# A change to a kernel

A Trainium2 kernel in Tile. Each change is traced through the code before it is run; then its result is given, and at the end why.

## The reference

~~~python
import numpy as np
import jax
import jax.numpy as jnp
def _softmax(x, axis=-1):
    return jax.nn.softmax(x, axis=axis)
def _gelu(x):
    return jax.nn.gelu(x, approximate=True)
def _silu(x):
    return jax.nn.silu(x)
def _sigmoid(x):
    return jax.nn.sigmoid(x)
def _layernorm(x, axis=-1, eps=1e-5):
    m = jnp.mean(x, axis=axis, keepdims=True)
    v = jnp.var(x, axis=axis, keepdims=True)
    return (x - m) / jnp.sqrt(v + eps)
def _scatter_add(tgt, idx, src, axis=0):
    return tgt.at[idx].add(src)
def _segment_sum(src, seg, n):
    return jax.ops.segment_sum(src, seg, n)
kernel_name = 'mk_adj_resnorm_d2_adj_128_c1771d'
def setup_inputs(seed: int = 0):
    np.random.seed(seed)
    _w = jnp.asarray
    def _rec_inputs():
        import jax
        import jax.numpy as jnp
        _gk = jax.random.key(seed)
        x = -0.0005207 + 1.001 * jax.random.normal(jax.random.fold_in(_gk, 1), (8, 2048, 128), jnp.float32)
        _a = jax.random.bernoulli(jax.random.fold_in(_gk, 2), 0.00195312, (2048, 2048))
        _a = jnp.logical_or(_a, jnp.swapaxes(_a, -1, -2))
        _a = jnp.logical_or(_a, jnp.eye(2048, dtype=bool))
        _af = _a.astype(jnp.float32)
        _af = _af * jax.random.uniform(jax.random.fold_in(_gk, 3), (2048, 2048), jnp.float32, 0.05, 5.22011)
        adj = _af
        return x, adj
    x, adj = _rec_inputs()
    def _L0_gnn_setup():
        import jax, jax.numpy as jnp
        import numpy as np
        B, N, D, OUT = (8, 2048, 128, 128)
        key = jax.random.key(seed)
        k1, k2, k3, k4, k5, k6 = jax.random.split(key, 6)
        stdv = 1.0 / np.sqrt(OUT)
        inputs = jax.random.normal(k1, (B, N, D), dtype=jnp.float32)
        relation = jax.random.normal(k2, (N, N), dtype=jnp.float32)
        gl = 1.0 / np.sqrt(2 * D + 1)
        g_w = jax.random.uniform(k3, (2 * D + 1,), minval=-gl, maxval=gl, dtype=jnp.float32)
        g_b = jax.random.uniform(k4, (), minval=-gl, maxval=gl, dtype=jnp.float32)
        weight = jax.random.uniform(k5, (D, OUT), minval=-stdv, maxval=stdv, dtype=jnp.float32)
        bias = jax.random.uniform(k6, (OUT,), minval=-stdv, maxval=stdv, dtype=jnp.float32)
        return {'inputs': inputs, 'relation': relation, 'g_w': g_w, 'g_b': g_b, 'weight': weight, 'bias': bias}
    _L0_gnn_all = _L0_gnn_setup()
    _L0_gnn_in = {k: v for k, v in _L0_gnn_all.items() if k in ('g_w', 'g_b', 'weight', 'bias', )}
    del _L0_gnn_all
    def _L1_gnn_setup():
        import jax, jax.numpy as jnp
        import numpy as np
        B, N, F_IN, F_OUT, ORDERS = (32, 2048, 128, 128, 2)
        NUM_MATRICES = 2 * ORDERS + 1
        def _cheb_hops(x0, A, orders):
            hops = []
            x1 = jnp.einsum('bnf,nw->bwf', x0, A)
            hops.append(x1)
            xk_1, xk_2 = (x1, x0)
            for _ in range(2, orders + 1):
                x2 = 2.0 * jnp.einsum('bnf,nw->bwf', xk_1, A) - xk_2
                hops.append(x2)
                xk_1, xk_2 = (x2, xk_1)
            return hops
        key = jax.random.key(seed)
        k1, k2, k3, k4, k5 = jax.random.split(key, 5)
        X = jax.random.normal(k1, (B, N, F_IN), dtype=jnp.float32)
        A1 = jax.random.uniform(k2, (N, N), dtype=jnp.float32) * (2.0 / N)
        A2 = jax.random.uniform(k3, (N, N), dtype=jnp.float32) * (2.0 / N)
        stdv = 1.0 / np.sqrt(F_OUT)
        Theta1 = jax.random.uniform(k4, (F_IN * NUM_MATRICES, F_OUT), dtype=jnp.float32, minval=-stdv, maxval=stdv)
        bias = jax.random.uniform(k5, (F_OUT,), dtype=jnp.float32, minval=-stdv, maxval=stdv)
        return {'X': X, 'A1': A1, 'A2': A2, 'Theta1': Theta1, 'bias': bias}
    _L1_gnn_all = _L1_gnn_setup()
    _L1_gnn_in = {k: v for k, v in _L1_gnn_all.items() if k in ('Theta1', 'bias', )}
    del _L1_gnn_all
    return {
        "x": x,
        "adj": adj,
        "L0_gnn_g_w": _L0_gnn_in["g_w"],
        "L0_gnn_g_b": _L0_gnn_in["g_b"],
        "L0_gnn_weight": _L0_gnn_in["weight"],
        "L0_gnn_bias": _L0_gnn_in["bias"],
        "L1_gnn_Theta1": _L1_gnn_in["Theta1"],
        "L1_gnn_bias": _L1_gnn_in["bias"],
    }
def reference(x, adj, L0_gnn_g_w, L0_gnn_g_b, L0_gnn_weight, L0_gnn_bias, L1_gnn_Theta1, L1_gnn_bias):
    import jax
    import jax.numpy as jnp
    def _L0_gnn_ref(inputs, relation, g_w, g_b, weight, bias):
        import jax, jax.numpy as jnp
        import numpy as np
        B, N, D, OUT = (8, 2048, 128, 128)
        b, n, d = inputs.shape
        w_j = g_w[:d]
        w_i = g_w[d:2 * d]
        w_r = g_w[2 * d]
        sj = inputs @ w_j
        si = inputs @ w_i
        res = si[:, :, None] + sj[:, None, :] + relation[None] * w_r + g_b
        agg = jnp.einsum('bij,bjd->bid', res, inputs)
        return agg @ weight + bias
    def _L1_gnn_ref(X, A1, A2, Theta1, bias):
        import jax, jax.numpy as jnp
        import numpy as np
        B, N, F_IN, F_OUT, ORDERS = (32, 2048, 128, 128, 2)
        NUM_MATRICES = 2 * ORDERS + 1
        def _cheb_hops(x0, A, orders):
            hops = []
            x1 = jnp.einsum('bnf,nw->bwf', x0, A)
            hops.append(x1)
            xk_1, xk_2 = (x1, x0)
            for _ in range(2, orders + 1):
                x2 = 2.0 * jnp.einsum('bnf,nw->bwf', xk_1, A) - xk_2
                hops.append(x2)
                xk_1, xk_2 = (x2, xk_1)
            return hops
        xs = [X] + _cheb_hops(X, A1, ORDERS) + _cheb_hops(X, A2, ORDERS)
        x = jnp.stack(xs, axis=2)
        b, n = (X.shape[0], X.shape[1])
        x = x.reshape(b, n, -1)
        out = jax.nn.relu(x @ Theta1 + bias)
        return out
    x = _layernorm(x + _L0_gnn_ref(x, adj, L0_gnn_g_w, L0_gnn_g_b, L0_gnn_weight, L0_gnn_bias), axis=-1)
    x = _layernorm(x + _L1_gnn_ref(x, adj, adj, L1_gnn_Theta1, L1_gnn_bias), axis=-1)
    return x
~~~

## The kernel

This version passes the check below. Lines that stand in the diff are not repeated here, as marked.

~~~python
from contextlib import ExitStack
import concourse.bass as bass
import concourse.tile as tile
from concourse import mybir
from concourse.masks import make_identity
from concourse._compat import with_exitstack
F32 = mybir.dt.float32
I32 = mybir.dt.int32
AF = mybir.ActivationFunctionType
ALU = mybir.AluOpType
AX = mybir.AxisListType
EPS = 1e-5
@with_exitstack
def kernel_body(
    ctx: ExitStack,
    tc: tile.TileContext,
    x: bass.AP,
    adj: bass.AP,
    g_w: bass.AP,
    g_b: bass.AP,
    weight: bass.AP,
    bias0: bass.AP,
    theta: bass.AP,
    bias1: bass.AP,
    out: bass.AP,
):
    nc = tc.nc
    P = 128
    B, N, D = x.shape
    NC = N // P
    NG = NC // 4
    HB = B // 2
    BD = B * D
    TW = 64
    NW = N // TW
    KL = 4
    ND = 6
# ... lines 38 to 55 stand in the diff
    rct = keep.tile([P, NW - 2 * ND, KL, TW], F32, name="rct")
    idx = keep.tile([P, KL * NW], I32, name="idx")
    idr = keep.tile([P, KL * NW], I32, name="idr")
    idt = keep.tile([P, KL * NW], I32, name="idt")
# ... lines 60 to 65 stand in the diff
        return w8.tile(shape, F32, name=name, tag="w8")
    def flat(t):
        return t.rearrange("p b f -> p (b f)")
    ident = const.tile([P, P], F32)
    make_identity(nc, ident)
    w_sb = const.tile([P, D], F32)
    nc.scalar.dma_start(out=w_sb, in_=weight)
    wr = const.tile([P, 1], F32)
    nc.scalar.dma_start(out=wr, in_=g_w[2 * D:2 * D + 1][None, :].to_broadcast([P, 1]))
    gb = const.tile([P, 1], F32)
    nc.scalar.dma_start(out=gb, in_=g_b[None, :].to_broadcast([P, 1]))
    wx = const.tile([P, D + 2], F32)
    with nc.allow_non_contiguous_dma(reason="two columns of 128 numbers"):
        nc.scalar.dma_start(out=wx[:, D:D + 2], in_=g_w[0:2 * D].rearrange("(t p) -> p t", p=P))
    b0row = const.tile([1, D], F32)
    nc.scalar.dma_start(out=b0row, in_=bias0[None, :])
    b1bc = const.tile([P, 1, D], F32)
    nc.scalar.dma_start(out=b1bc[:, 0, :], in_=bias1[None, :].to_broadcast([P, D]))
    th = const.tile([P, 5, D], F32)
    nc.scalar.dma_start(out=th, in_=theta.rearrange("(m p) f -> p m f", p=P))
    nc.vector.tensor_scalar(wx[:, 0:D], w_sb, wr, None, op0=ALU.mult)
    nc.vector.tensor_add(th[:, 4, :], th[:, 2, :], th[:, 4, :])
    nc.vector.tensor_sub(th[:, 2, :], th[:, 0, :], th[:, 4, :])
    nc.vector.tensor_add(th[:, 0, :], th[:, 4, :], th[:, 4, :])
    nc.vector.tensor_add(th[:, 1, :], th[:, 1, :], th[:, 3, :])
    epst = const.tile([P, 1], F32)
    nc.vector.memset(epst, EPS)
    e8 = const.tile([1, B + 1], F32)
    nc.vector.memset(e8, 0.0)
    nc.vector.memset(e8[:, B:B + 1], 1.0)
    ones = const.tile([P, P], F32)
    nc.vector.memset(ones, 1.0)
    zero = const.tile([P, NW], F32)
    nc.vector.memset(zero, 0.0)
    sel = const.tile([P, 32], F32)
    nc.vector.tensor_add(sel, ident[:, 0:32], ident[:, 32:64])
    nc.vector.tensor_add(sel, sel, ident[:, 64:96])
    nc.vector.tensor_add(sel, sel, ident[:, 96:128])
    numi = const.tile([P, NC], I32)
    nc.gpsimd.iota(numi, pattern=[[P, NC]], base=1, channel_multiplier=1)
    num = const.tile([P, NC], F32)
    nc.vector.tensor_copy(num, numi)
    coli = const.tile([P, KL, NC, 2], I32)
    nc.gpsimd.iota(coli, pattern=[[0, KL], [1, NC], [0, 2]], base=0, channel_multiplier=0)
    col = const.tile([P, KL, NC, 2], F32)
    nc.vector.tensor_copy(col, coli)
    lti = const.tile([P, P], I32)
    nc.gpsimd.iota(lti, pattern=[[1, P]], base=1, channel_multiplier=0)
    lt = const.tile([P, P], F32)
    nc.vector.tensor_copy(lt, lti)
    nc.vector.tensor_scalar(lt, lt, num[:, 0:1], None, op0=ALU.is_ge)
    si = const.tile([P, NC, B + 1], F32)
    nc.vector.memset(si, 1.0)
    flip = [0]
    def evict(dst, src, dve=None):
        flip[0] ^= 1
        if flip[0] if dve is None else dve:
            nc.vector.tensor_copy(dst, src)
        else:
            nc.scalar.copy(dst, src)
    def transpose4(srcs, name, t=None, dve=None):
        pt = p_tr.tile([P, 4, P], F32, name=f"pt_{name}", tag="pt")
        for i, s in enumerate(srcs):
            nc.tensor.transpose(pt[:, i, :], s, ident)
        if t is None:
            t = trp.tile([P, 4, P], F32, name=f"tr_{name}", tag="tr")
        evict(t, pt, dve)
        return t
    def batches_t(src, name, dve=None):
        return [
            transpose4([src[:, h * HB + i, :] for i in range(4)], f"{name}_{h}", dve=dve)
            for h in range(2)
        ]
    def layernorm(z, name):
        st = small.tile([P, 4, B], F32, name=f"st_{name}", tag="st")
        nc.vector.tensor_reduce(st[:, 0], z, AX.X, ALU.add)
        nc.vector.tensor_scalar(st[:, 1], st[:, 0], 1.0 / D, None, op0=ALU.mult)
        nc.vector.tensor_sub(z, z, st[:, 1][:, :, None].to_broadcast([P, B, D]))
        for h in range(2):
            hs = slice(h * HB, (h + 1) * HB)
            sq = small.tile([P, HB, D], F32, name=f"sq_{name}_{h}", tag="sq", bufs=1)
            nc.scalar.activation(sq, z[:, hs, :], AF.Square)
            nc.vector.tensor_reduce(st[:, 2, hs], sq, AX.X, ALU.add)
        nc.scalar.activation(st[:, 3], st[:, 2], AF.Sqrt, bias=epst, scale=1.0 / D)
        rs = small.tile([P, B], F32, name=f"rs_{name}", tag="rs")
        nc.vector.reciprocal(rs, st[:, 3])
        nc.vector.tensor_mul(z, z, rs[:, :, None].to_broadcast([P, B, D]))
    def load_x(c, name, q):
# ... lines 154 to 172 stand in the diff
    def column_sums(c0, xs):
        for h in range(2):
            for j in range(4):
                nc.tensor.matmul(
                    pcs[h][32 * j:32 * j + 32], s1[:, c0 + j, h, :],
                    xs[c0 + j][:, h * HB:(h + 1) * HB, :],
                    start=(c0 == 0), stop=(c0 == NC - 4), skip_group_check=True,
                    tile_position=(0, 32 * j),
                )
# ... lines 182 to 228 stand in the diff
    cs4 = rows4("cs4")
    for h in range(2):
        evict(cs4[:, h * HB:(h + 1) * HB, :], pcs[h])
    pcq = p_tr.tile([P, B, 2], F32, name="pcq", tag="pt")
    for b in range(B):
        nc.tensor.matmul(
            pcq[:, b, :], cs4[:, b, :], sel[:, 0:2 + b % HB:1 + b % HB], start=True, stop=True
        )
    nc.vector.tensor_copy(lq[:, 0:(B - 1) * (B + 2) + 1:B + 2], pcq[:, :, 0])
    nc.vector.tensor_copy(lq3[:, :, B], pcq[:, :, 1])
    ub = const.tile([B + 1, B, D], F32)
    for h in range(2):
        pu = p_sm.tile([B + 1, HB, D], F32, name=f"pu{h}", tag="sm")
        for i in range(HB):
# ... lines 243 to 334 stand in the diff
    nc.vector.tensor_scalar(
        rown, pl[:, 0:P], 0.0, float(PAD + 1), op0=ALU.is_equal, op1=ALU.mult
    )
    nc.vector.scalar_tensor_tensor(rown, pl[:, 0:P], -1.0, rown, op0=ALU.add, op1=ALU.add)
    nc.vector.tensor_copy(idx, rown)
    col2 = col.rearrange("p k c t -> p (k c t)")
    colt = const.tile([P, KL * NW], F32)
    row2 = const.tile([P, KL * NW], F32)
    nc.vector.tensor_scalar(row2, col2, float(ND), float(PAD), op0=ALU.is_lt, op1=ALU.mult)
    nc.vector.scalar_tensor_tensor(colt, col2, -float(ND), row2, op0=ALU.add, op1=ALU.add)
    nc.vector.scalar_tensor_tensor(row2, colt, float(N), rown, op0=ALU.mult, op1=ALU.add)
    nc.vector.tensor_copy(idt, row2)
    nc.vector.scalar_tensor_tensor(row2, rown, float(NC), col2, op0=ALU.mult, op1=ALU.add)
    nc.vector.tensor_copy(idr, row2)
    miss = const.tile([P, 2], F32)
    nc.vector.tensor_reduce(miss[:, 0:1], mk2, AX.X, ALU.add)
    nc.vector.tensor_reduce(miss[:, 1:2], has, AX.X, ALU.add)
    nc.vector.tensor_sub(miss[:, 0:1], miss[:, 0:1], miss[:, 1:2])
    nc.tensor.matmul(
        pl[0:1, P:P + 1], miss[:, 0:1], ones[:, 0:1], start=True, stop=True, skip_group_check=True
    )
    nc.vector.tensor_scalar(over, pl[0:1, P:P + 1], 0.5, None, op0=ALU.is_gt)
    def gather(out, src, ids, k, w, rows):
        nc.gpsimd.indirect_dma_start(
            out=out, out_offset=None, in_=src,
            in_offset=bass.IndirectOffsetOnAxis(ap=ids[:, k * NW + w:k * NW + w + 1], axis=0),
# ... lines 361 to 550 stand in the diff
]
_OUTS = [((8, 2048, 128), "float32")]
def kernel(**inputs):
    import numpy as _np
    import concourse.bacc as _bacc
    import concourse.tile as _tile
    from concourse import mybir as _mybir
    from concourse.bass_utils import run_bass_kernel_spmd as _run
    nc = _bacc.Bacc("TRN2", target_bir_lowering=False, num_devices=1)
    arrays, args = {}, []
    for name in _INS:
        a = _np.atleast_1d(_np.ascontiguousarray(inputs[name]))
        arrays[f"in_{name}_dram"] = a
        args.append(nc.dram_tensor(f"in_{name}_dram", a.shape, _mybir.dt.from_np(a.dtype), kind="ExternalInput").ap())
    for i, (shape, dtype) in enumerate(_OUTS):
        dt = _mybir.dt.from_np(_np.dtype(dtype))
        args.append(nc.dram_tensor(f"out_{i}_dram", shape, dt, kind="ExternalOutput").ap())
    with _tile.TileContext(nc) as tc:
        kernel_body(tc, *args)
    r = _run(nc, [arrays], core_ids=[0])
    got = tuple(r.results[0][f"out_{i}_dram"] for i in range(len(_OUTS)))
    return got[0]
~~~

## The check

Each version is built for the chip and then run in the instruction-level simulator with its race detector on. The run must end, and the outputs must be finite and agree with the reference within bounds. A version can fail by a data race, a semaphore race, a deadlock, NaN or inf, wrong values, a read of memory that it has not written, or a refusal by the build. The simulator fills memory that was never written with NaN and refuses most reads of bytes that still belong to an earlier tile. Tile gives a tile its slot at its first write; tiles of one tag take their slots in the order in which the code first writes them, while other ready work may be reordered; a deadlock over slots is found when the kernel is built.

## Change 1, to the kernel above

~~~diff
--- before.py
+++ after.py
@@ -38,18 +38,20 @@
     PAD = 40000
     assert D == P and B == 8 and NW == 32
     y0_d = nc.dram_tensor("y0_d", (N, BD), F32).ap()
-    rt_d = nc.dram_tensor("rt_d", (NC - ND, N, P), F32).ap()
+    rr_d = nc.dram_tensor("rr_d", (NC - ND, N, 2, P), F32).ap()
     u_d = nc.dram_tensor("u_d", (N, BD), F32).ap()
     y_d = nc.dram_tensor("y_d", (N, BD), F32).ap()
+    xt_d = nc.dram_tensor("xt_d", (ND, P, BD), F32).ap()
     x1_d = nc.dram_tensor("x1_d", (N, BD), F32).ap()
     const = ctx.enter_context(tc.tile_pool(name="const", bufs=1))
     keep = ctx.enter_context(tc.tile_pool(name="keep", bufs=1))
     ypool = ctx.enter_context(tc.tile_pool(name="ypool", bufs=1))
-    w4 = ctx.enter_context(tc.tile_pool(name="w4", bufs=7))
+    w4 = ctx.enter_context(tc.tile_pool(name="w4", bufs=5))
+    stg = ctx.enter_context(tc.tile_pool(name="stg", bufs=2))
     w8 = ctx.enter_context(tc.tile_pool(name="w8", bufs=4))
     trp = ctx.enter_context(tc.tile_pool(name="trp", bufs=3))
     small = ctx.enter_context(tc.tile_pool(name="small", bufs=2))
-    p_acc = ctx.enter_context(tc.tile_pool(name="p_acc", bufs=4, space=bass.MemoryType.PSUM))
+    p_acc = ctx.enter_context(tc.tile_pool(name="p_acc", bufs=1, space=bass.MemoryType.PSUM))
     p_tr = ctx.enter_context(tc.tile_pool(name="p_tr", bufs=2, space=bass.MemoryType.PSUM))
     p_sm = ctx.enter_context(tc.tile_pool(name="p_sm", bufs=2, space=bass.MemoryType.PSUM))
     rc = keep.tile([P, NW, KL, TW], F32, name="rc")
@@ -60,6 +62,7 @@
     has = keep.tile([P, KL * NW], F32, name="has")
     over = keep.tile([1, 1], I32, name="over")
     Y = [ypool.tile([P, B, D], F32, name=f"Y{c}", tag=f"Y{c}") for c in range(NC)]
+    bank = [p_acc.tile([P, HB, D], F32, name=f"acc{n}", tag=f"acc{n}") for n in range(4)]
     def rows4(name):
         return w4.tile([P, B, D], F32, name=name, tag="w4")
     def rows8(name, shape):
@@ -154,19 +157,25 @@
         t = rows4(f"{name}{c}")
         q.dma_start(out=t, in_=x[:, c * P:(c + 1) * P, :].rearrange("b p f -> p b f"))
         return t
-    def load_rows(c, name):
-        a = rows8(f"{name}{c}", [P, N])
+    def load_rows(c, name, a=None):
+        if a is None:
+            a = rows8(f"{name}{c}", [P, N])
         nc.sync.dma_start(out=a, in_=adj[c * P:(c + 1) * P, :])
         return a
-    def transpose_rows(c, a, dve):
-        at = rows8(f"at{c}", [P, NC, P])
+    def transpose_rows(c, a, dve, at=None):
+        if at is None:
+            at = rows8(f"at{c}", [P, NC, P])
         for g in range(NG):
             transpose4(
                 [a[:, (4 * g + i) * P:(4 * g + i + 1) * P] for i in range(4)], f"a{c}_{g}",
                 at[:, 4 * g:4 * g + 4, :], dve,
             )
         return at
-    s1 = rows8("s1", [P, NC, 2, 32])
+    rc2 = rc.rearrange("p w k f -> p (w k f)")
+    rct2 = rct.rearrange("p w k f -> p (w k f)")
+    ams = [rc2[:, n * N:(n + 1) * N] for n in range(3)]
+    ats = [rct2[:, n * N:(n + 1) * N].rearrange("p (c i) -> p c i", i=P) for n in range(2)]
+    s1 = rct2[:, 2 * N:2 * N + NC * 64].rearrange("p (c h m) -> p c h m", h=2, m=32)
     nc.vector.memset(s1, 0.0)
     nc.vector.memset(s1[:, :, :, 0:1], 1.0)
     pcs = [p_sm.tile([P, HB, D], F32, name=f"pcs{h}", tag="sm") for h in range(2)]
@@ -182,47 +191,147 @@
     mk = const.tile([P, NC, NW], F32)
     mkt = const.tile([P, NC, NW], F32)
     nc.vector.memset(mkt[:, :, 0:2 * ND], 0.0)
-    def mask_rows(c):
-        a = load_rows(c, "am")
+    NA = 3
+    first_at = {}
+    def mask_rows(n, c):
+        a = load_rows(c, "am", ams[n % 3])
         nc.vector.tensor_reduce(
             mk[:, c, :], a.rearrange("p (w f) -> p w f", f=TW), AX.X, ALU.max,
             apply_absolute_value=True,
         )
-        if c == 0:
-            return transpose_rows(c, a, False)
+        if c < NA:
+            first_at[c] = transpose_rows(c, a, False)
         if c >= ND:
-            at = transpose_rows(c, a, False)
+            at = transpose_rows(c, a, False, ats[c % 2])
             nc.vector.tensor_reduce(
                 mkt[:, :, 2 * c:2 * c + 2], at.rearrange("p j (t f) -> p j t f", f=TW), AX.X,
                 ALU.max, apply_absolute_value=True,
             )
-            nc.scalar.dma_start(out=rt_d[c - ND].rearrange("(j p) i -> p j i", p=P), in_=at)
-    at0 = None
-    xs = {0: load_x(0, "x", nc.sync)}
-    xts = batches_t(xs[0], "x0", False)
-    for c in range(NC):
-        nxt = None
-        if c + 1 < NC:
-            xs[c + 1] = load_x(c + 1, "x", nc.sync)
-            nxt = batches_t(xs[c + 1], f"x{c + 1}", False)
+            nc.scalar.dma_start(
+                out=rr_d[c - ND, :, 0, :].rearrange("(j p) i -> p j i", p=P), in_=at
+            )
+    xs = {}
+    acc0 = bank[0:2]
+    def y_chunk(c):
+        xs[c] = load_x(c, "x", nc.sync)
+        xt = batches_t(xs[c], f"x{c}", False)
         for b in range(0, B, 2):
-            py = p_acc.tile([P, 2, 256], F32, name=f"py{c}_{b}", tag="acc")
+            py = bank[2 + b // 2 % 2].rearrange("p b f -> p (b f)").rearrange(
+                "p (i f) -> p i f", i=2
+            )
             for i in range(2):
                 nc.tensor.matmul(
-                    py[:, i, 0:D + 2], xts[b // HB][:, (b + i) % HB, :], wx,
+                    py[:, i, 0:D + 2], xt[b // HB][:, (b + i) % HB, :], wx,
                     start=True, stop=True,
                 )
-            evict(Y[c][:, b:b + 2, :], py[:, :, 0:D])
+            nc.scalar.copy(Y[c][:, b:b + 2, :], py[:, :, 0:D])
             nc.vector.tensor_scalar(
                 s1[:, c, b // HB, 1 + b % HB:3 + b % HB], py[:, :, D], gb, None, op0=ALU.add
             )
             nc.scalar.copy(si[:, c, b:b + 2], py[:, :, D + 1])
-        if c % 4 == 0 and c:
-            column_sums(c - 4, xs)
-        made = mask_rows((ND + c) % NC)
-        at0 = made if made is not None else at0
-        xts = nxt
-    column_sums(NC - 4, xs)
+        for h in range(2):
+            nc.tensor.matmul(
+                acc0[h], first_at[0][:, c, :], Y[c][:, h * HB:(h + 1) * HB, :],
+                start=(c == 0), stop=False, skip_group_check=True,
+            )
+        if c % 4 == 3:
+            column_sums(c - 3, xs)
+    order = list(range(NA)) + list(range(ND, NC)) + list(range(NA, ND))
+    for n, c in enumerate(order):
+        mask_rows(n, c)
+        if n % 2 == 0:
+            y_chunk(n // 2)
+    def si_t(c):
+        pst = p_tr.tile([B + 1, P], F32, name=f"pst{c}", tag="pt")
+        nc.tensor.transpose(pst, si[:, c, :], ident)
+        sit = small.tile([B + 1, P], F32, name=f"sit{c}", tag="sit")
+        nc.scalar.copy(sit, pst)
+        return sit
+    par = [0]
+    def acc_pair():
+        par[0] ^= 1
+        return bank[2 * par[0]:2 * par[0] + 2]
+    def rank1(c, accs):
+        sit = si_t(c)
+        for h in range(2):
+            nc.tensor.matmul(
+                accs[h], sit, ub[:, h * HB:(h + 1) * HB, :],
+                start=False, stop=(c < ND), skip_group_check=True,
+            )
+    def finish0(c, accs, xr):
+        x1 = rows4(f"z0_{c}")
+        for h in range(2):
+            hs = slice(h * HB, (h + 1) * HB)
+            nc.vector.tensor_add(x1[:, hs, :], accs[h], xr[:, hs, :])
+        layernorm(x1, f"0_{c}")
+        return x1
+    def make_u(c, z, xt):
+        for h in range(2):
+            transpose4([z[:, h * HB + i, :] for i in range(4)], f"p{c}_{h}",
+                       xt[:, h * HB:(h + 1) * HB, :])
+        if c < ND:
+            nc.scalar.dma_start(out=xt_d[c], in_=flat(xt))
+        u = rows4(f"u{c}")
+        for h in range(2):
+            pp = p_sm.tile([P, HB, D], F32, name=f"pp{c}_{h}", tag="sm")
+            for i in range(HB):
+                nc.tensor.matmul(
+                    pp[:, i, :], xt[:, h * HB + i, :], th[:, 0, :], start=True, stop=True
+                )
+            nc.scalar.copy(u[:, h * HB:(h + 1) * HB, :], pp)
+        nc.scalar.dma_start(out=u_d[c * P:(c + 1) * P, :], in_=flat(u))
+    mk2 = mk.rearrange("p c w -> p (c w)")
+    nc.vector.tensor_max(mk, mk, mkt)
+    nc.vector.tensor_scalar(mk, mk, 0.0, None, op0=ALU.is_gt)
+    for t in range(2):
+        nc.vector.memset(mk2[:, t::2 * NC + 2], 0.0)
+    nc.vector.tensor_mul(mkt, mk, num[:, :, None].to_broadcast([P, NC, NW]))
+    rank = p_tr.tile([P, NC, NW], F32, name="rank", tag="pt")
+    nc.tensor.matmul(rank, lt, mk, start=True, stop=False, skip_group_check=True)
+    for c in range(NC - 1):
+        nc.tensor.matmul(
+            rank[:, c + 1:, :], ones, mk[:, c, None, :].to_broadcast([P, NC - 1 - c, NW]),
+            start=False, stop=(c == NC - 2), skip_group_check=True,
+        )
+    LW, LH = 11, 9
+    first = [-1, 2, 6, 9]
+    enc = rc2[:, 3 * N:3 * N + KL * LW * NW].rearrange("p (k c w) -> p k c w", k=KL, c=LW)
+    for k in range(KL):
+        lo, hi = max(first[k], 0), min(first[k] + LW, NC)
+        e = enc[:, k, lo - first[k]:hi - first[k], :]
+        nc.vector.scalar_tensor_tensor(
+            e, rank[:, lo:hi, :], float(P * k), mkt[:, lo:hi, :], op0=ALU.is_gt, op1=ALU.mult
+        )
+        nc.vector.scalar_tensor_tensor(
+            e, rank[:, lo:hi, :], float(P * (k + 1)), e, op0=ALU.is_le, op1=ALU.mult
+        )
+    cand = rc2[:, 0:LW * P].rearrange("p (c n) -> p c n", n=P)
+    for g in range(0, LW, 4):
+        ng = min(4, LW - g)
+        pm = p_tr.tile([P, 4, P], F32, name=f"pm{g}", tag="pt")
+        for i in range(ng):
+            for k in range(KL):
+                nc.tensor.matmul(
+                    pm[NW * k:NW * k + NW, i, :],
+                    enc[:, k, g + i, :] if 0 <= first[k] + g + i < NC else zero, ident,
+                    start=True, stop=True, skip_group_check=True, tile_position=(0, NW * k),
+                )
+        evict(cand[:, g:g + ng, :], pm[:, 0:ng, :], g != 4)
+    lists = const.tile([P, P], F32)
+    def list_round(r):
+        top = lists[:, 8 * r:8 * r + 8]
+        part = cand[:, LW - LH:, :] if r < P // 16 else cand[:, :LH, :]
+        part = part.rearrange("p c n -> p (c n)")
+        nc.vector.max(top, part)
+        nc.vector.match_replace(part, top, part, 0.0)
+    for c in range(NC):
+        if c >= NC // 2:
+            y_chunk(c)
+            for r in range(2):
+                list_round(2 * (c - NC // 2) + r)
+        nc.scalar.dma_start(out=y0_d[c * P:(c + 1) * P, :], in_=flat(Y[c]))
+    for c in range(ND, NC):
+        nc.sync.dma_start(out=rr_d[c - ND, :, 1, :], in_=adj[:, c * P:(c + 1) * P])
     lq = const.tile([P, B * (B + 1)], F32)
     nc.vector.memset(lq, 0.0)
     lq3 = lq.rearrange("p (b m) -> p b m", b=B)
@@ -243,92 +352,7 @@
             nc.tensor.matmul(pu[:, i, :], lq3[:, h * HB + i, :], w_sb, start=True, stop=False)
             nc.tensor.matmul(pu[:, i, :], e8, b0row, start=False, stop=True)
         nc.vector.tensor_copy(ub[:, h * HB:(h + 1) * HB, :], pu)
-    def si_t(c):
-        pst = p_tr.tile([B + 1, P], F32, name=f"pst{c}", tag="pt")
-        nc.tensor.transpose(pst, si[:, c, :], ident)
-        sit = small.tile([B + 1, P], F32, name=f"sit{c}", tag="sit")
-        nc.scalar.copy(sit, pst)
-        return sit
-    def acc_pair(name):
-        return [p_acc.tile([P, HB, D], F32, name=f"{name}_{h}", tag="acc") for h in range(2)]
-    def finish0(c, accs, xr, z=None):
-        x1 = rows4(f"z0_{c}") if z is None else z
-        for h in range(2):
-            hs = slice(h * HB, (h + 1) * HB)
-            nc.vector.tensor_add(x1[:, hs, :], accs[h], xr[:, hs, :])
-        layernorm(x1, f"0_{c}")
-        if z is None:
-            nc.scalar.dma_start(out=x1_d[c * P:(c + 1) * P, :], in_=flat(x1))
-        return x1
-    def make_u(c, z):
-        xt = batches_t(z, f"p{c}")
-        u = rows4(f"u{c}")
-        for h in range(2):
-            pp = p_sm.tile([P, HB, D], F32, name=f"pp{c}_{h}", tag="sm")
-            for i in range(HB):
-                nc.tensor.matmul(pp[:, i, :], xt[h][:, i, :], th[:, 0, :], start=True, stop=True)
-            nc.scalar.copy(u[:, h * HB:(h + 1) * HB, :], pp)
-        nc.scalar.dma_start(out=u_d[c * P:(c + 1) * P, :], in_=flat(u))
-    def dense0(c, at):
-        sit = si_t(c)
-        accs = acc_pair(f"acc0_{c}")
-        for h in range(2):
-            hs = slice(h * HB, (h + 1) * HB)
-            for j in range(NC):
-                nc.tensor.matmul(
-                    accs[h], at[:, j, :], Y[j][:, hs, :], start=(j == 0), stop=False
-                )
-            nc.tensor.matmul(accs[h], sit, ub[:, hs, :], start=False, stop=True)
-        return accs
-    at, xr = at0, load_x(0, "xr", nc.sync)
-    accs = dense0(0, at)
-    mk2 = mk.rearrange("p c w -> p (c w)")
-    nc.vector.tensor_max(mk, mk, mkt)
-    nc.vector.tensor_scalar(mk, mk, 0.0, None, op0=ALU.is_gt)
-    for t in range(2):
-        nc.vector.memset(mk2[:, t::2 * NC + 2], 0.0)
-    nc.vector.tensor_mul(mkt, mk, num[:, :, None].to_broadcast([P, NC, NW]))
-    rank = p_sm.tile([P, NC, NW], F32, name="rank", tag="sm")
-    tc.keep_in_program_order(
-        nc.tensor.matmul(rank, lt, mk, start=True, stop=False, skip_group_check=True)
-    )
-    for c in range(NC - 1):
-        nc.tensor.matmul(
-            rank[:, c + 1:, :], ones, mk[:, c, None, :].to_broadcast([P, NC - 1 - c, NW]),
-            start=False, stop=(c == NC - 2), skip_group_check=True,
-        )
-    LW, LH = 11, 9
-    first = [-1, 2, 6, 9]
-    enc = rows8("enc", [P, KL, LW, NW])
-    for k in range(KL):
-        lo, hi = max(first[k], 0), min(first[k] + LW, NC)
-        e = enc[:, k, lo - first[k]:hi - first[k], :]
-        nc.vector.scalar_tensor_tensor(
-            e, rank[:, lo:hi, :], float(P * k), mkt[:, lo:hi, :], op0=ALU.is_gt, op1=ALU.mult
-        )
-        nc.vector.scalar_tensor_tensor(
-            e, rank[:, lo:hi, :], float(P * (k + 1)), e, op0=ALU.is_le, op1=ALU.mult
-        )
-    cand = rows8("cand", [P, LW, P])
-    for g in range(0, LW, 4):
-        ng = min(4, LW - g)
-        pm = p_sm.tile([P, 4, P], F32, name=f"pm{g}", tag="sm")
-        for i in range(ng):
-            for k in range(KL):
-                nc.tensor.matmul(
-                    pm[NW * k:NW * k + NW, i, :],
-                    enc[:, k, g + i, :] if 0 <= first[k] + g + i < NC else zero, ident,
-                    start=True, stop=True, skip_group_check=True, tile_position=(0, NW * k),
-                )
-        evict(cand[:, g:g + ng, :], pm[:, 0:ng, :], g != 4)
-    lists = const.tile([P, P], F32)
-    for r in range(P // 8):
-        top = lists[:, 8 * r:8 * r + 8]
-        part = cand[:, LW - LH:, :] if r < P // 16 else cand[:, :LH, :]
-        part = part.rearrange("p c n -> p (c n)")
-        nc.vector.max(top, part)
-        nc.vector.match_replace(part, top, part, 0.0)
-    pl = p_sm.tile([P, KL * NW + 1], F32, name="pl", tag="sm")
+    pl = p_tr.tile([P, KL * NW + 1], F32, name="pl", tag="pt")
     nc.tensor.transpose(pl[:, 0:P], lists, ident)
     nc.vector.tensor_scalar(has, pl[:, 0:P], 0.0, None, op0=ALU.is_gt)
     rown = const.tile([P, KL * NW], F32)
@@ -361,190 +385,232 @@
             bounds_check=rows - 1, oob_is_err=False,
         )
     adj128 = adj.rearrange("n (c f) -> (n c) f", f=P)
-    rt128 = rt_d.rearrange("c n f -> (c n) f")
-    def gather_r(c, tr):
-        st = rows4(f"{'t' if tr else 'r'}g{c}")
-        st4 = flat(st).rearrange("p (t k f) -> p t k f", t=2, k=KL)
+    rr128 = rr_d.rearrange("c n m f -> (c n) (m f)")
+    def gather_r(c):
+        m = 2 if c >= ND else 1
+        parts = []
         for t in range(2):
+            w = 2 * c + t
+            if t == 0 or m == 2:
+                st = stg.tile([P, 2 * KL * P], F32, name=f"rg{w}", tag="st")
+            st4 = st.rearrange("p (n k m f) -> p n k m f", n=3 - m, k=KL, m=m)[:, t * (2 - m)]
             for k in range(KL):
                 gather(
-                    st4[:, t, k, :], rt128 if tr else adj128, idt if tr else idr, k, 2 * c + t,
-                    N * (NC - ND) if tr else N * NC,
+                    st4[:, k].rearrange("p m f -> p (m f)"), rr128 if m == 2 else adj128,
+                    idt if m == 2 else idr, k, w, N * (NC - ND) if m == 2 else N * NC,
                 )
-        return c, tr, st4
-    def keep_r(c, tr, st4):
-        for t in range(2):
-            w = 2 * c + t
-            tc.keep_in_program_order(nc.vector.tensor_mul(
-                rct[:, w - 2 * ND] if tr else rc[:, w], st4[:, t, :, TW * t:TW * t + TW],
-                has[:, w::NW][:, :, None].to_broadcast([P, KL, TW]),
-            ))
-    jobs = [(c, True) for c in range(ND, NC)] + [(c, False) for c in range(NC)]
-    for c in range(NC):
-        nc.scalar.dma_start(out=y0_d[c * P:(c + 1) * P, :], in_=flat(Y[c]))
-    pending, waiting = None, []
+            parts.append((w, st4[:, :, :, TW * t:TW * t + TW], m))
+        return parts
+    def keep_r(w, st, m):
+        hw = has[:, w::NW][:, :, None].to_broadcast([P, KL, TW])
+        if m == 2:
+            tc.keep_in_program_order(nc.vector.tensor_mul(rct[:, w - 2 * ND], st[:, :, 0, :], hw))
+        tc.keep_in_program_order(nc.vector.tensor_mul(rc[:, w], st[:, :, m - 1, :], hw))
+    jobs = list(range(ND, NC)) + list(range(ND))
+    waiting = []
+    def next_job():
+        for j in waiting:
+            keep_r(*j)
+        waiting[:] = gather_r(jobs.pop(0)) if jobs else []
+    def keep_xt(c):
+        return rows4(f"xt{c}")
+    pending, accs, xr = None, acc0, load_x(0, "xr", nc.sync)
+    rank1(0, accs)
     for c in range(ND):
-        if c >= 2:
-            for j in waiting:
-                keep_r(*j)
-            waiting = [gather_r(*jobs.pop(0)) for _ in range(2)]
         xr1, at1 = None, None
         if c + 1 < ND:
             xr1 = load_x(c + 1, "xr", nc.sync)
-            at1 = transpose_rows(c + 1, load_rows(c + 1, "ar"), None)
+            at1 = first_at[c + 1] if c + 1 < NA else transpose_rows(
+                c + 1, load_rows(c + 1, "ar"), None
+            )
+        if c >= 2:
+            next_job()
         z = finish0(c, accs, xr)
         if c + 1 < ND:
-            accs = dense0(c + 1, at1)
-        if c >= 2:
-            for j in waiting:
-                keep_r(*j)
-            waiting = [gather_r(*jobs.pop(0)) for _ in range(1 + c % 2)]
+            accs = acc_pair()
+            for j in range(NC):
+                if j == 8 and c >= 1:
+                    next_job()
+                for h in range(2):
+                    nc.tensor.matmul(
+                        accs[h], at1[:, j, :], Y[j][:, h * HB:(h + 1) * HB, :],
+                        start=(j == 0), stop=False, skip_group_check=True,
+                    )
+            rank1(c + 1, accs)
+        if c >= 1:
+            next_job()
         if pending is not None:
             make_u(*pending)
-        pending, xr = (c, z), xr1
-    for j in waiting:
-        keep_r(*j)
-    make_u(*pending)
+        pending, xr = (c, z, rows4(f"xt{c}")), xr1
     def fetch(src, name, out=None):
         t = rows4(name) if out is None else out
         load = nc.sync.dma_start(out=flat(t), in_=src)
         if out is not None:
             tc.keep_in_program_order(load)
         return t
-    def rest0(prod, room):
-        pending = None
+    NG4 = 12
+    G = [flat(y) for y in Y[:NG4]]
+    turn = [0]
+    spare = Y[NG4:]
+    for n in range(4):
+        pair = rows8(f"x1p{n}", [P, 2, B, D])
+        spare += [pair[:, 0], pair[:, 1]]
+    for n in range((NW - 2 * ND) * KL * TW // BD):
+        spare.append(rct2[:, n * BD:(n + 1) * BD].rearrange("p (b f) -> p b f", b=B))
+    x1t = dict(zip(list(range(ND, NC)) + list(range(ND)), spare))
+    own = {}
+    def fetch_own(i, src, c):
+        t = fetch(src[c * P:(c + 1) * P, :], f"own{i}_{c}")
+        r = small.tile([P, P], F32, name=f"rd{i}_{c}", tag="rd", bufs=3)
+        nc.sync.dma_start(
+            out=r, in_=rr_d[c - ND, c * P:(c + 1) * P, 0, :] if i == 0
+            else adj[c * P:(c + 1) * P, c * P:(c + 1) * P],
+        )
+        own[i, c] = t, r
+    def own_rows(i, c, accs, start):
+        t, r = own.pop((i, c))
+        for h in range(2):
+            nc.tensor.matmul(
+                accs[h], r, t[:, h * HB:(h + 1) * HB, :], start=start, stop=False,
+                skip_group_check=True,
+            )
+    def listed_rows(i, src, c, accs, ks):
+        for k in ks:
+            rows = min(first[k] + LW, NC) * P
+            gs = []
+            for t in range(2):
+                g = G[turn[0] % NG4]
+                turn[0] += 1
+                gather(g, src[0:rows, :], idx, k, 2 * c + t, rows)
+                gs.append(g)
+            for h in range(2):
+                for t in range(2):
+                    w = 2 * c + t
+                    nc.tensor.matmul(
+                        accs[h][TW * t:TW * t + TW],
+                        rc[:, w, k, :] if i else rct[:, w - 2 * ND, k, :],
+                        gs[t][:, h * HB * D:(h + 1) * HB * D],
+                        start=False, stop=(k == KL - 1), skip_group_check=True,
+                        tile_position=(0, TW * t),
+                    )
+    with nc.allow_non_contiguous_dma(reason="512-byte rows of a diagonal block"):
         for c in range(ND, NC):
+            fetch_own(0, y0_d, c)
             xr = load_x(c, "xs", nc.sync)
-            sit = si_t(c)
-            accs = prod(c)
+            if c > ND and c % 2 == 1 or not jobs:
+                next_job()
+            accs = acc_pair()
+            own_rows(0, c, accs, True)
+            rank1(c, accs)
+            listed_rows(0, y0_d, c, accs, range(KL))
+            make_u(*pending)
+            z = finish0(c, accs, xr)
+            pending = (c, z, x1t[c])
+        assert not jobs and not waiting
+        for c in range(ND):
+            fetch(xt_d[c], f"xt_{c}", x1t[c])
+        make_u(*pending)
+        def hop(i, src):
+            def begin(c):
+                fetch_own(i, src, c)
+                accs = acc_pair()
+                for h in range(2):
+                    for b in range(HB):
+                        nc.tensor.matmul(
+                            accs[h][:, b, :], x1t[c][:, h * HB + b, :], th[:, i, :],
+                            start=True, stop=False, skip_group_check=True,
+                        )
+                own_rows(i, c, accs, False)
+                return accs
+            def end(c, accs):
+                z = rows4(f"z{i}_{c}")
+                for h in range(2):
+                    hs = slice(h * HB, (h + 1) * HB)
+                    if i == 1:
+                        evict(z[:, hs, :], accs[h], h == 1)
+                        continue
+                    pt = p_tr.tile([P, HB, P], F32, name=f"pt_r{c}_{h}", tag="pt")
+                    for b in range(HB):
+                        nc.tensor.transpose(pt[:, b, :], x1t[c][:, h * HB + b, :], ident)
+                    nc.vector.tensor_add(z[:, hs, :], accs[h], b1bc.to_broadcast([P, HB, D]))
+                    nc.vector.scalar_tensor_tensor(
+                        z[:, hs, :], z[:, hs, :], 0.0, pt, op0=ALU.max, op1=ALU.add
+                    )
+                if i == 1:
+                    nc.scalar.dma_start(out=y_d[c * P:(c + 1) * P, :], in_=flat(z))
+                else:
+                    layernorm(z, f"1_{c}")
+                    nc.scalar.dma_start(
+                        out=out[:, c * P:(c + 1) * P, :].rearrange("b p f -> p b f"), in_=z
+                    )
+            early = [begin(0)]
+            listed_rows(i, src, 0, early[0], (0, 1))
+            early.append(begin(1))
+            listed_rows(i, src, 1, early[1], (0, 1))
+            for c in range(NC):
+                if c < 2:
+                    accs = early[c]
+                    listed_rows(i, src, c, accs, (2, 3))
+                else:
+                    accs = begin(c)
+                    listed_rows(i, src, c, accs, range(KL))
+                end(c, accs)
+        hop(1, u_d)
+        hop(2, y_d)
+    def blocks(name, src, c, tr):
+        accs = acc_pair()
+        for n in range(NC):
+            rows = fetch(src[n * P:(n + 1) * P, :], f"{name}{c}_{n}")
+            r = small.tile([P, P], F32, name=f"r{name}{c}_{n}", tag="rd", bufs=3)
+            i, j = (c, n) if tr else (n, c)
+            nc.sync.dma_start(out=r, in_=adj[i * P:(i + 1) * P, j * P:(j + 1) * P])
+            if tr:
+                pr = p_tr.tile([P, P], F32, name=f"pr{c}_{n}", tag="pt")
+                nc.tensor.transpose(pr, r, ident)
+                nc.vector.tensor_copy(r, pr)
             for h in range(2):
                 nc.tensor.matmul(
-                    accs[h], sit, ub[:, h * HB:(h + 1) * HB, :],
-                    start=False, stop=True, skip_group_check=True,
+                    accs[h], r, rows[:, h * HB:(h + 1) * HB, :],
+                    start=(n == 0), stop=False, skip_group_check=True,
                 )
-            z = finish0(c, accs, xr, room.get(c))
-            if pending is not None:
-                make_u(*pending)
-            pending = (c, z)
-        make_u(*pending)
-    def hop(i, prod, room):
+        return accs
+    many = nc.values_load(over, min_val=0, max_val=1)
+    with tc.If(many == 1), nc.allow_non_contiguous_dma(reason="512-byte rows of a block"):
         for c in range(NC):
-            x1 = room.get(c)
-            if x1 is None or (i == 0 and c < ND):
-                x1 = fetch(x1_d[c * P:(c + 1) * P, :], f"x1_{i}_{c}", x1)
-            xt = batches_t(x1, f"q{i}_{c}", True)
-            accs = prod(c)
-            for h in range(2):
-                for b in range(HB):
-                    nc.tensor.matmul(
-                        accs[h][:, b, :], xt[h][:, b, :], th[:, 1 + i, :],
-                        start=False, stop=(b == HB - 1), skip_group_check=True,
-                    )
-            z = rows4(f"z{i}_{c}")
-            for h in range(2):
-                hs = slice(h * HB, (h + 1) * HB)
-                if i == 0:
-                    nc.scalar.copy(z[:, hs, :], accs[h])
-                else:
+            xr = load_x(c, "xd", nc.sync)
+            accs = blocks("d0", y0_d, c, True)
+            rank1(c, accs)
+            z = finish0(c, accs, xr)
+            nc.scalar.dma_start(out=x1_d[c * P:(c + 1) * P, :], in_=flat(z))
+            make_u(c, z, rows4(f"xtd{c}"))
+        for i, src in ((1, u_d), (2, y_d)):
+            for c in range(NC):
+                x1 = fetch(x1_d[c * P:(c + 1) * P, :], f"x1_{i}_{c}")
+                xt = batches_t(x1, f"q{i}_{c}", True)
+                accs = blocks(f"d{i}", src, c, False)
+                for h in range(2):
+                    for b in range(HB):
+                        nc.tensor.matmul(
+                            accs[h][:, b, :], xt[h][:, b, :], th[:, i, :],
+                            start=False, stop=(b == HB - 1), skip_group_check=True,
+                        )
+                z = rows4(f"zd{i}_{c}")
+                for h in range(2):
+                    hs = slice(h * HB, (h + 1) * HB)
+                    if i == 1:
+                        nc.scalar.copy(z[:, hs, :], accs[h])
+                        continue
                     nc.vector.tensor_add(z[:, hs, :], accs[h], b1bc.to_broadcast([P, HB, D]))
                     nc.vector.scalar_tensor_tensor(
                         z[:, hs, :], z[:, hs, :], 0.0, x1[:, hs, :], op0=ALU.max, op1=ALU.add
                     )
-            if i == 0:
-                nc.scalar.dma_start(out=y_d[c * P:(c + 1) * P, :], in_=flat(z))
-            else:
-                layernorm(z, f"1_{c}")
-                nc.scalar.dma_start(
-                    out=out[:, c * P:(c + 1) * P, :].rearrange("b p f -> p b f"), in_=z
-                )
-    many = nc.values_load(over, min_val=0, max_val=1)
-    with tc.If(many == 0) as cmp:
-        NG4 = 12
-        G = [flat(y) for y in Y[:NG4]]
-        turn = [0]
-        spare = Y[NG4:]
-        for n in range(4):
-            pair = rows8(f"x1p{n}", [P, 2, B, D])
-            spare += [pair[:, 0], pair[:, 1]]
-        room = dict(zip(range(ND, NC), spare))
-        spare = spare[NC - ND:]
-        old = rct.rearrange("p w k f -> p (w k f)")
-        for n in range((NW - 2 * ND) * KL * TW // BD):
-            spare.append(old[:, n * BD:(n + 1) * BD].rearrange("p (b f) -> p b f", b=B))
-        room1 = dict(room)
-        room1.update(zip(range(ND), spare))
-        def sparse(i, src, tr, when):
-            def prod(c):
-                mine = [gather_r(*jobs.pop(0))] if c in when and jobs else []
-                own = fetch(src[c * P:(c + 1) * P, :], f"own{i}_{c}")
-                r = small.tile([P, P], F32, name=f"rd{i}_{c}", tag="rd")
-                nc.sync.dma_start(
-                    out=r, in_=rt_d[c - ND, c * P:(c + 1) * P, :] if tr
-                    else adj[c * P:(c + 1) * P, c * P:(c + 1) * P],
-                )
-                accs = acc_pair(f"as{i}_{c}")
-                for h in range(2):
-                    nc.tensor.matmul(
-                        accs[h], r, own[:, h * HB:(h + 1) * HB, :],
-                        start=True, stop=False, skip_group_check=True,
+                if i == 1:
+                    nc.scalar.dma_start(out=y_d[c * P:(c + 1) * P, :], in_=flat(z))
+                else:
+                    layernorm(z, f"d_{c}")
+                    nc.scalar.dma_start(
+                        out=out[:, c * P:(c + 1) * P, :].rearrange("b p f -> p b f"), in_=z
                     )
-                for k in range(KL):
-                    gs = []
-                    for t in range(2):
-                        g = G[turn[0] % NG4]
-                        turn[0] += 1
-                        gather(g, src, idx, k, 2 * c + t, N)
-                        gs.append(g)
-                    for h in range(2):
-                        for t in range(2):
-                            w = 2 * c + t
-                            nc.tensor.matmul(
-                                accs[h][TW * t:TW * t + TW],
-                                rct[:, w - 2 * ND, k, :] if tr else rc[:, w, k, :],
-                                gs[t][:, h * HB * D:(h + 1) * HB * D],
-                                start=False, stop=False, skip_group_check=True,
-                                tile_position=(0, TW * t),
-                            )
-                for j in mine:
-                    keep_r(*j)
-                return accs
-            return prod
-        with nc.allow_non_contiguous_dma(reason="512-byte rows of a diagonal block"):
-            rest0(sparse(0, y0_d, True, range(ND + 1, NC, 2)), room)
-            hop(0, sparse(1, u_d, False, range(NC)), room1)
-            hop(1, sparse(2, y_d, False, ()), room1)
-    with cmp.Else():
-        def dense0_rest(c):
-            at = rows8(f"ab{c}", [P, NC, P])
-            nc.sync.dma_start(out=at, in_=rt_d[c - ND].rearrange("(j p) i -> p j i", p=P))
-            accs = acc_pair(f"ar_{c}")
-            for h in range(2):
-                for j in range(NC):
-                    nc.tensor.matmul(
-                        accs[h], at[:, j, :], Y[j][:, h * HB:(h + 1) * HB, :],
-                        start=(j == 0), stop=False, skip_group_check=True,
-                    )
-            return accs
-        def dense(i, src):
-            def prod(c):
-                accs = acc_pair(f"ad{i}_{c}")
-                for n in range(NC):
-                    own = fetch(src[n * P:(n + 1) * P, :], f"dn{i}_{c}_{n}")
-                    r = small.tile([P, P], F32, name=f"r{i}_{c}_{n}", tag="rd")
-                    nc.sync.dma_start(
-                        out=r, in_=adj[n * P:(n + 1) * P, c * P:(c + 1) * P]
-                    )
-                    for h in range(2):
-                        nc.tensor.matmul(
-                            accs[h], r, own[:, h * HB:(h + 1) * HB, :],
-                            start=(n == 0), stop=False, skip_group_check=True,
-                        )
-                return accs
-            return prod
-        with nc.allow_non_contiguous_dma(reason="512-byte rows of a block"):
-            rest0(dense0_rest, {})
-            hop(0, dense(1, u_d), {})
-            hop(1, dense(2, y_d), {})
 _INS = [
     "x", "adj", "L0_gnn_g_w", "L0_gnn_g_b", "L0_gnn_weight", "L0_gnn_bias",
     "L1_gnn_Theta1", "L1_gnn_bias",
~~~

### Trace

1. Hunks in order.
- Pools: `rt_d` becomes `rr_d` (10, 2048, 2, 128); `xt_d` is new; `w4` 7→5 slots; new `stg` with 2 slots; `p_acc` holds four fixed tiles `bank[0..3]`.
- `load_rows` and `transpose_rows` take destinations; `ams`, `ats`, `s1` become views of `rc`/`rct`.
- `mask_rows`/`y_chunk`: `first_at` on tag `w8`; chunk 0 accumulates in `bank[0:2]`, `py` in `bank[2:4]`; `rank`, `pm`, `pl` move to tag `pt`; `enc`, `cand` sit in `rc`.
- `gather_r`, `keep_r`, `next_job` use `stg`.
- The sparse path becomes unconditional: `listed_rows`, and `begin`/`end` in `hop` on the fixed banks.
- A dense redo runs under `tc.If(many == 1)`.

2. Views. `rc2` has 32·4·64 = 8192 columns: `ams` cover 0–6143 and `enc` covers 6144–7551. `rct2` has 20·256 = 5120 columns: `ats` cover 0–4095 and `s1` covers 4096–5119. `cand` (0–1407) overlays `ams[0]` inside one tile, where Tile tracks the overlap. All views fit. The unwritten `enc` entries are k=0 column 0 and k=3 columns 7–10; the guard `0 <= first[k] + g + i < NC` replaces exactly those with `zero`.

3. Space. PSUM: 4 + 2 + 2 = 8 banks; `pl` needs 129·4 = 516 bytes. SBUF: `w4` loses 8 KiB, `stg` adds 2·4 KiB, and `rd` with `bufs=3` adds 512 bytes. The growth is small.

4. First loop. `order` has 16 entries, so `y_chunk(0..7)` run at even n and 8–15 run in the next loop. `first_at[0]` is made at n=0, before `y_chunk(0)` reads it. `mask_rows` covers c = 0–2, 6–15, 3–5, so all of `mk` is written before `tensor_max`. Consecutive c ≥ 6 alternate over `ats[c % 2]`.

5. Do the slots suffice early on? `w4`: `column_sums(c - 3, xs)` frees x0–x3 at c=3, so four are live and the fifth slot takes x4. `w8`: at0–at2 hold three slots. At c=2 `ar3` takes the fourth; `at3` needs one more, and at0 was last read in `y_chunk(15)`. `pcs` holds both `sm` slots until `cs4`, and `rank`, `pm`, `pl` no longer ask for `sm`.

6. Do the `w4` slots suffice in the `ND` loop? First writes run xr0, xr1, z0, xr2, z1, then xt0 and u0 in `make_u` at c=1. xr0 and xr1 die in `finish0`. At xt0 the live tiles are z0, xr2, z1; xt0 makes four, z0 dies after its transposes, and u0 fits. Later trips repeat this. In the c = 6..15 loop the order is own, xr, (xt5), u, z with one pending z: at most five, and own dies before `make_u`. No cycle appears.

7. `next_job` count. ND loop: c=1 has 2 calls, c=2–4 have 3 each, c=5 has 2, for 13 calls, which pop 6..15, 0, 1, 2. Second loop: c=7, 9, 11 pop 3, 4, 5; c=12 sees `not jobs`, keeps job 5 and empties `waiting`. The assert holds. `rct` windows are all kept by call 11, before c=6 reads them. Each call keeps before it gathers, and m=2 takes both `stg` slots, which the keeps release. The `x1t[2..5]` fetches into `rct2` come after the last `listed_rows(0, ...)`.

8. Do skipped gather rows leave NaN for `keep_r`? Indices of `PAD` exceed `bounds_check`, so those rows are not written, and `has` multiplies them by 0, which keeps a NaN. Before, the staging tiles were `w4` slots that earlier tiles had filled. `stg` is a new pool whose first writer is a partial gather. The k=3 list holds ranks 385–512 of a 64-column window. With about 8 off-diagonal entries per row in each direction's union, a window touches about 64·8 = 512 entries over 2048 rows, roughly 440 distinct rows outside its own block. So the k=3 list is partly empty, and `st[:, :, 0, :]` is read over skipped rows. Whether the gather fills skipped rows, and whether the pool address overlays older data, is not shown; the Trainium skill does not say. The pools are entered together, so `stg` has no earlier owner. If skipped rows keep their bytes, the read meets NaN. In the passing code the same skip would read bytes of an earlier `w4` tile, which the simulator refuses, and that code passed. This indicates that the gather counts as writing its whole destination, and it leaves the value open. The suspicion stays possible, not certain.

9. Written-bits in `begin`. Each `accs[h]` is one bank of 4·128 fp32. The loop issues four matmuls `accs[h][:, b, :]`, every one with `start=True`. The Trainium skill, "PSUM — Partial Sum Buffer", states that a first matmul clears the written-bits of the whole 2 KiB bank on the quadrants it writes, and that a later matmul without the flag overwrites where the bit is clear. By hand, for all 128 partitions:
- b=0 clears the bank and sets columns 0–127.
- b=1 clears the bank and sets 128–255.
- b=2 clears the bank and sets 256–383.
- b=3 clears the bank and sets 384–511.

10. `own_rows(i, c, accs, False)` then writes the whole of `accs[h]` with `start=start` False. The Trainium skill, "TensorE: Matmul & The Clock Gate", states that matmuls start and end in program order. Columns 0–383 have clear bits and are overwritten; only b=3 accumulates. The term `x1t·th[:, i]` is lost for batches 0–2 and 4–6 in both hops. `skip_group_check=True` is passed, so the group check is switched off. The removed `hop` avoided this by starting with the whole-bank `r`·`own` matmul and adding the theta terms with `start=False`.

11. Size of the loss. x1 has unit variance and theta entries are uniform within ±0.088; `th[:, 1]` is a sum of two such blocks, giving a term of about √128·0.07 ≈ 0.8 per element, which hop 2 then multiplies by the adjacency. That is far outside rounding, and it is finite.

12. Does the dense branch repair it? It runs only if `over` is 1, that is, when some window has an entry that its lists do not hold. About 440 rows against 512 places makes that unlikely, so the sparse result stands.

13. Remaining places. `acc0` keeps `bank[0:2]` while `py` uses banks 2–3, and the first `acc_pair()` returns `bank[2:4]`. `early` holds both pairs, and `begin(2)` follows `end(0)` on the same pair. The `py` evictions by ScalarE and VectorE share a bank within one tile, which Tile serializes. The sliced sources `src[0:rows, :]` start at offset 0, and rows = 1280, 1664, 2048, 2048 cover each list's chunks. `rr_d[..., 1, :]` is a DRAM copy of contiguous 512-byte rows, written before the first gather.

14. Weighing. Space and slots close. The unwritten `stg` rows of step 8 could surface first as NaN, but that rests on gather behaviour not shown. The repeated `start=True` in `begin` loses six of eight batches' theta terms on every schedule. The forecast is a run that ends with finite, wrong values.

Verdict before the run: it gives wrong values (chance of passing: 3 in 100).

### Result

The version produced NaN or inf.

~~~text
NonfiniteError: rg12_1479 has 5376 nan elements, 16.40625%
~~~

## Trying a fix

Step 8 found it: `rg12_1479` is the first `stg` tile; 5376 NaN of 32768 elements read by `keep_r` (128·4·64) are 84 skipped rows of 64. A finite fill must precede the gathers. Steps 9 and 10's `begin` fault, hidden behind it, needs the whole-bank product first.

~~~diff
--- before.py
+++ after.py
@@ -394,4 +394,5 @@
             if t == 0 or m == 2:
                 st = stg.tile([P, 2 * KL * P], F32, name=f"rg{w}", tag="st")
+                nc.vector.memset(st, 0.0)
             st4 = st.rearrange("p (n k m f) -> p n k m f", n=3 - m, k=KL, m=m)[:, t * (2 - m)]
             for k in range(KL):
@@ -515,11 +516,11 @@
                 fetch_own(i, src, c)
                 accs = acc_pair()
+                own_rows(i, c, accs, True)
                 for h in range(2):
                     for b in range(HB):
                         nc.tensor.matmul(
                             accs[h][:, b, :], x1t[c][:, h * HB + b, :], th[:, i, :],
-                            start=True, stop=False, skip_group_check=True,
+                            start=False, stop=False, skip_group_check=True,
                         )
-                own_rows(i, c, accs, False)
                 return accs
             def end(c, accs):
~~~

Each staging tile is zeroed before its gathers, so a skipped row gives 0 times `has`, which is 0. The whole-bank `own_rows` matmul now starts each group and the theta terms add to set bits. No space is added. The memset becomes the first write that takes a `stg` slot; it follows the `keep_r` calls that free the slot, so a cycle is unlikely. A value fault further down the sparse path remains the main risk. Chance of passing: 80 in 100.

The patched version passed the check.

The run confirms that the fill before the gathers cures the NaN; the patched version was not run on a chip. No run tested the `begin` hunk alone, so "`begin` fault, hidden behind it" is unproven. That hunk makes the theta products wait for the fetch of the block's own rows. The patch fills all 26 staging tiles, where one fill of each of the two slots would likely do. No other place needs mending.

## Why change 1 failed

A gather with a bounds check and `oob_is_err=False` leaves the destination rows of out-of-range indices as they were. The run shows this skip, and multiplying by `has` does not clear it, since NaN·0 is NaN. In the original kernel the staging tile came from `rows4`, whose `w4` slots likely held finite earlier data.

On a chip (not run) the skipped rows would hold leftover SBUF bytes, harmful only where these are NaN or inf patterns.

The trace in hindsight. Step 8 found the place but left it open: "This indicates that the gather counts as writing its whole destination, and it leaves the value open." The message shows that skipped rows keep their bytes. The printed code already pointed to this read: `stg` has no writer besides the gather, the old tile sat in used `w4` slots, and this read comes long before `hop`. Step 14 should have ranked it first.

Steps 9 to 11 and 14 called the repeated `start=True` in `begin` a loss "on every schedule". No run bears that out: the failing version stopped earlier, and the patched version changed `begin` together with the fill. The PSUM rule given in step 9 supports the reading if `start` sets that flag. How `start` maps to the flag is not printed, so the forecast of wrong values stays undecided.

Step 2 lists the unwritten `enc` entries incompletely: k=2 column 10 is also unwritten, since `first[2] + 10` = 16 is not below `NC`. The same guard replaces it with `zero`, so no fault follows.

To carry over. When the destination of a bounds-checked gather that skips rows moves to a new pool or tile, check who wrote those bytes before the first read. A later multiply by a 0/1 mask does not remove NaN from rows that were never written.
